# A change to a kernel

A Trainium2 kernel in raw Bass. Each change is traced through the code before it is run; then its result is given, and at the end why.

## The inputs

From the reference program:

~~~python
kernel_name = 'mk_decoder_preln_d2_seqx_r8_780c8b'
~~~

The reference program's inputs, by name, type and shape:

~~~text
x: float32 [64, 64, 128]
ctx_1024: float32 [64, 64, 128]
mask_Bx1x1xS2_ff0: float32 [64, 1, 1, 64]
L0_attn_W_qkv: float32 [128, 384]
L0_attn_b_qkv: float32 [384]
L0_attn_W_out: float32 [128, 128]
L0_attn_b_out: float32 [128]
L0_attn_w_sur: float32 [128]
L0_attn_b_sur: float32 []
L0_attn_threshold: float32 []
L0_xattn_tgt_bias: float32 [1, 1, 64, 64]
L0_xattn_src_wq: float32 [128, 128]
L0_xattn_src_bq: float32 [128]
L0_xattn_src_wk: float32 [128, 128]
L0_xattn_src_bk: float32 [128]
L0_xattn_src_wv: float32 [128, 128]
L0_xattn_src_bv: float32 [128]
L0_xattn_src_wo: float32 [128, 128]
L0_xattn_src_bo: float32 [128]
L0_xattn_tgt_wq: float32 [128, 128]
L0_xattn_tgt_bq: float32 [128]
L0_xattn_tgt_wk: float32 [128, 128]
L0_xattn_tgt_bk: float32 [128]
L0_xattn_tgt_wv: float32 [128, 128]
L0_xattn_tgt_bv: float32 [128]
L0_xattn_tgt_wo: float32 [128, 128]
L0_xattn_tgt_bo: float32 [128]
L0_xattn_lstm_w: float32 [384, 512]
L0_xattn_lstm_b: float32 [512]
L0_xattn_ffn_w1: float32 [128, 512]
L0_xattn_ffn_b1: float32 [512]
L0_xattn_ffn_w2: float32 [512, 128]
L0_xattn_ffn_b2: float32 [128]
L0_ffn_w_red: float32 [128, 16]
L0_ffn_wg: float32 [8, 16]
L0_ffn_W1: float32 [8, 128, 256]
L0_ffn_b1: float32 [8, 256]
L0_ffn_W2: float32 [8, 256, 128]
L0_ffn_b2: float32 [8, 128]
L1_attn_wq: float32 [128, 1024]
L1_attn_wk: float32 [128, 1024]
L1_attn_wv: float32 [128, 1024]
L1_attn_wo: float32 [1024, 128]
L1_attn_W1: float32 [16, 64, 64]
L1_attn_b1: float32 [16, 1, 64]
L1_attn_theta: float32 [16, 64, 1]
L1_attn_theta_bias: float32 [16, 1, 1]
L1_attn_alpha: float32 [64]
L1_attn_gamma: float32 [16, 1, 64]
L1_attn_beta: float32 [16, 1, 64]
L1_xattn_w1: float32 [128, 512]
L1_xattn_b1: float32 [512]
L1_xattn_w2: float32 [512, 128]
L1_xattn_b2: float32 [128]
L1_xattn_g1: float32 [128]
L1_xattn_beta1: float32 [128]
L1_xattn_g2: float32 [128]
L1_xattn_beta2: float32 [128]
L1_xattn_g3: float32 [128]
L1_xattn_beta3: float32 [128]
L1_ffn_gate_W: float32 [128, 8]
L1_ffn_W1: float32 [8, 128, 256]
L1_ffn_b1: float32 [8, 256]
L1_ffn_W2: float32 [8, 256, 128]
L1_ffn_b2: float32 [8, 128]
~~~

## The kernel

This version passes the check below. Parts that the changes do not touch are left out, as marked.

~~~python
import itertools
from contextlib import ExitStack
import numpy as np
import concourse.bass as bass
from concourse import mybir
F32 = mybir.dt.float32
BF16 = mybir.dt.bfloat16
ACT = mybir.ActivationFunctionType
ALU = mybir.AluOpType
AX_X = mybir.AxisListType.X
P = 128
C = 128
SEQ = 64
BATCH = 64
TOKENS = SEQ * BATCH
TILES = TOKENS // P
GT = 4
GB = 2 * GT
GN = GT * P
GROUPS = TILES // GT
# ... lines 21 to 33 left out
E = 8
EH = 256
EC = EH // P
# ... lines 37 to 41 left out
EXPERT_TILES = TILES + E - 1
# ... lines 43 to 46 left out
class Signals:
# ... lines 48 to 55 left out
    def runs(self):
        nums = sorted(s.num for s in self.made.values())
        starts = [n for n in nums if n - 1 not in nums]
        ends = [n + 1 for n in nums if n + 1 not in nums]
        return [range(a, b) for a, b in zip(starts, ends)]
# ... lines 61 to 70 left out
class Shared:
    def __init__(self, four_banks, nc, I, out, sb, tiles, pair, bank, x_all, seq_x, seq_c, arena, ident, eps5, eps6, one, x_cur,
                 ctx_cur, x_norm, lstm_wx, lstm_wh, lstm_b, ln_vector, ln_scalar, transpose_tiles):
        self.nc, self.I, self.out, self.sb, self.tiles, self.pair, self.bank = nc, I, out, sb, tiles, pair, bank
        self.x_all, self.seq_x, self.seq_c, self.arena, self.ident = x_all, seq_x, seq_c, arena, ident
        self.eps5, self.eps6, self.one, self.x_cur, self.ctx_cur, self.x_norm = eps5, eps6, one, x_cur, ctx_cur, x_norm
# ... lines 77 to 79 left out
def bcast(ap, axis, count):
    a = ap.unsqueeze(axis)
    shape = list(a.shape)
    shape[axis] = count
    return a.broadcast_to(shape)
# ... lines 85 to 90 left out
def _build(nc, I, out, whole):
    def sb(name, shape, stack=whole, dtype=F32):
        return stack.enter_context(nc.sbuf_tensor(name, shape, dtype))
# ... lines 94 to 97 left out
    def bank(i):
        return pair[i // 2][:, (i % 2) * 512:(i % 2) * 512 + 512]
    x_all = sb("x_all", [P, TILES, C])
    seq_x = sb("seq_x", [P, TOKENS])
    ident = sb("ident", [P, P])
    eps5 = sb("eps5", [P, 1])
    eps6 = sb("eps6", [P, 1])
    x_cur = sb("x_cur", [P, GT, C])
# ... lines 106 to 114 left out
    arena = sb("arena", [P, 3 * TOKENS])
    def ln_vector(e, S, tag, src, dst, affine=None):
# ... lines 117 to 123 left out
        for t in range(GT):
            nc.vector.tensor_scalar(dst[:, t, :], src[:, t, :], ln_moments[:, t, 0:1], ln_rstd[:, t:t + 1],
                                    ALU.subtract, ALU.mult).then_inc(S["ln_unit"], 1)
        if affine is not None:
            gain, shift = affine
            e.wait_ge(S["ln_unit"], GT * (n + 1))
            nc.vector.tensor_tensor(dst, dst, bcast(gain, 1, GT), ALU.mult).then_inc(S[f"{tag}_gained"], 1)
            e.wait_ge(S[f"{tag}_gained"], 1)
            nc.vector.tensor_tensor(dst, dst, bcast(shift, 1, GT), ALU.add).then_inc(S[f"{tag}_done"], 1)
# ... lines 133 to 139 left out
    def transpose_tiles(e, S, ready, ready_count, src, dst_bank, done):
        for t in range(GT):
            e.wait_ge(S[ready], ready_count(t))
            nc.tensor.transpose(dst_bank[:, t * P:(t + 1) * P], src[:, t, :], ident[:, :]).then_inc(S[done], 1)
    seq_c = arena[:, 0:TOKENS]
    lstm_wx = arena[:, TOKENS:TOKENS + 2 * GATES * C].rearrange("p (k n) -> p k n", k=2)
    m = Shared(lower, nc, I, out, sb, tiles, pair, bank, x_all, seq_x, seq_c, arena, ident, eps5, eps6, one, x_cur, ctx_cur,
# ... lines 147 to 152 stand in the diff
        phase_a(m, mem_a)
    with ExitStack() as mem_c:
        m.stack_c = mem_c
        w = phase_b(m, mem_c)
        m.c_xT = sb("c_xT", [P, GN], mem_c)
        m.h_cur = sb("h_cur", [P, GN], mem_c)
# ... lines 159 to 168 left out
def phase_a(m, stack):
    four_banks = m.four_banks
    nc, I, tiles, pair, bank, ident = m.nc, m.I, m.tiles, m.pair, m.bank, m.ident
    x_all, x_cur, ctx_cur, x_norm = m.x_all, m.x_cur, m.ctx_cur, m.x_norm
# ... lines 173 to 175 left out
    def sb(name, shape):
        return m.sb(name, shape, stack)
    w_qk = sb("w_qk", [P, 2 * C + 1])
    b_qk = sb("b_qk", [P, 2 * C + 1])
    w_v = {k: sb(f"w_v_{k}", [P, C]) for k in ("lor", "src", "tgt")}
    b_v = {k: sb(f"b_v_{k}", [P, C]) for k in ("lor", "src", "tgt")}
    w_o = {k: sb(f"w_o_{k}", [P, C]) for k in ("lor", "src", "tgt")}
# ... lines 183 to 195 left out
    x_once = sb("x_once", [P, GN])
# ... lines 197 to 202 left out
    heads = {k: (sb(f"qT_{k}", [P, GN]), sb(f"kT_{k}", [P, GB, HG, SEQ])) for k in ("lor", "src", "tgt")}
    V = {k: sb(f"V_{k}", [P, GB, PAIRS, PW]) for k in ("lor", "src", "tgt")}
    ring = {"lor": 3, "mha": 3}
# ... lines 206 to 213 left out
    room = [TOKENS + 2 * GATES * C]
# ... lines 215 to 222 left out
    oT = {k: in_arena(GN) for k in ("lor", "src", "tgt")}
# ... lines 224 to 226 left out
    with ExitStack() as sems:
        S = Signals(nc, sems)
        loads = [
# ... lines 230 to 243 left out
        for n, k in enumerate(("src", "tgt")):
            loads += [(w_v[k][:, :], I[f"L0_xattn_{k}_wv"]), (b_v[k][:, :], row(I[f"L0_xattn_{k}_bv"])),
                      (w_o[k][:, :], I[f"L0_xattn_{k}_wo"]),
                      (b_o_col[:, n:n + 1], I[f"L0_xattn_{k}_bo"].unsqueeze(1))]
            for s in "qk":
                loads += [(w_head[k + s][:, :], I[f"L0_xattn_{k}_w{s}"]),
                          (b_head[k + s][:, :], I[f"L0_xattn_{k}_b{s}"].unsqueeze(1))]
        for half in range(2):
            rows = slice(half * SEQ, half * SEQ + SEQ)
            loads += [(tgt_bias[rows, :], I["L0_xattn_tgt_bias"])]
        with nc.Block() as block:
            @block.sync
            def _(sp):
                for dst, src in loads:
                    sp.dma_start(dst, src).then_inc(S["inputs_loaded"], 16)
                sp.wait_ge(S["inputs_loaded"], 16 * len(loads))
            @block.vector
# ... lines 261 to 266 stand in the diff
                dve.wait_ge(S["V_cleared"], len(V))
                for k in V:
                    for half in range(2):
                        rows = slice(half * SEQ, half * SEQ + SEQ)
                        col = 2 * D + half
                        nc.vector.memset(V[k][rows, :, :, col:col + 1], 1.0)
                dve.wait_ge(S["head_rows"], 3)
# ... lines 274 to 276 left out
                dve.wait_ge(S["inputs_loaded"], 16 * len(loads))
# ... lines 278 to 283 left out
            def _(pool):
                nc.gpsimd.memset(ident[:, :], 0.0).then_inc(S["ident_cleared"], 1)
# ... lines 286 to 295 left out
                nc.gpsimd.affine_select(out=ident[:, :], in_=ident[:, :], compare_op=ALU.not_equal, fill=1.0,
# ... lines 297 to 310 left out
    class Units:
        def __init__(self, pre, lor, mha):
            self.pre, self.lor, self.mha = pre, lor, mha
            present = lambda order: [name for name in order if (lor if name[0] == "L" else mha)]
# ... lines 315 to 319 left out
    def place(name):
        stream = "lor" if name[0] == "L" else "mha"
# ... lines 322 to 339 left out
    def turn_tensor(e, S, U, name, half):
# ... lines 341 to 347 left out
        for p in range(4 * half, 4 * half + 4):
            tr = nc.tensor.transpose(pair[2][:, p * P:(p + 1) * P], score[stream][:, u % ring[stream], 2 * p:2 * p + 2, :],
                                     ident[:, :])
# ... lines 351 to 469 left out
        nc.gpsimd.tensor_tensor(ax, ax, score["lor"][:, u % ring["lor"], :, :], ALU.add).then_inc(S["lor_arg"], 1)
# ... lines 471 to 478 left out
    def moments_vector(e, S, tag, src):
        stats, moments, logvar, rstd = ln[tag]
        for t in range(GT):
            nc.vector.bn_stats(stats[:, t, :], src[:, t, :]).then_inc(S[f"{tag}_stats"], 1)
        for t in range(GT):
            e.wait_ge(S[f"{tag}_stats"], t + 1)
            nc.vector.bn_aggr(moments[:, t, :], stats[:, t, :]).then_inc(S[f"{tag}_moments"], 1)
    def rstd_scalar(e, S, tag):
        stats, moments, logvar, rstd = ln[tag]
        e.wait_ge(S[f"{tag}_moments"], GT)
        nc.scalar.activation(logvar[:, :], moments[:, :, 1], ACT.Ln, bias=eps5[:, 0:1]).then_inc(S[f"{tag}_logvar"], 1)
        e.wait_ge(S[f"{tag}_logvar"], 1)
        nc.scalar.activation(rstd[:, :], logvar[:, :], ACT.Exp, scale=-0.5).then_inc(S[f"{tag}_rstd"], 1)
    def unit_vector(e, S, tag, src, dst):
        stats, moments, logvar, rstd = ln[tag]
# ... lines 494 to 676 left out
        values_half_tensor(LOR_V_BANK[half], x_twice, "lor", half).then_inc(S[f"lor_v{half}"], 1)
# ... lines 678 to 684 left out
    def copy_cur_gpsimd(pool, S, U, group):
        if U.lor:
            nc.gpsimd.tensor_copy(x_cur[:, :, :], x_all[:, bass.ds(group * GT, GT), :]).then_inc(S["x_cur"], 1)
# ... lines 688 to 736 left out
            tr = nc.tensor.transpose(bank(0)[:, t * P:(t + 1) * P], o_tm["lor"][:, t, :], ident[:, :])
# ... lines 738 to 748 left out
            mm = nc.tensor.matmul(bank(1)[:, t * P:(t + 1) * P], oT["lor"][:, t * P:(t + 1) * P],
                                  w_o["lor"][:, :], start=True, stop=True)
        mm.then_inc(S["lor_y"], 1)
    def lor_add_vector(dve, S, U):
        if not U.lor:
            return
        dve.wait_ge(S["x_cur"], 1)
        dve.wait_ge(S["lor_y"], 1)
        x_flat = x_cur[:, :, :].rearrange("q t c -> q (t c)")
        nc.vector.tensor_tensor(x_flat, x_flat, bank(1), ALU.add).then_inc(S["lor_added"], 1)
        dve.wait_ge(S["lor_added"], 1)
        nc.vector.tensor_tensor(x_cur[:, :, :], x_cur[:, :, :], bcast(b_o_lor[:, :], 1, GT), ALU.add)\
            .then_inc(S["lor_added"], 1)
    def cur_moments_vector(dve, S, U):
        if U.lor:
            dve.wait_ge(S["lor_added"], 2)
            moments_vector(dve, S, "ln2", x_cur)
# ... lines 766 to 768 left out
    def cur_unit_vector(dve, S, U):
        if U.lor:
            unit_vector(dve, S, "ln2", x_cur, x_norm)
    def store_gpsimd(pool, S, U, group):
        if U.lor:
            pool.wait_ge(S["lor_added"], 2)
            nc.gpsimd.tensor_copy(x_all[:, bass.ds(group * GT, GT), :], x_cur[:, :, :])
    def normed2_tensor(pe, S, U):
        if not U.lor:
            return
        for t in range(GT):
            pe.wait_ge(S["ln2_unit"], t + 1)
            tr = nc.tensor.transpose(bank(2)[:, t * P:(t + 1) * P], x_norm[:, t, :], ident[:, :])
# ... lines 782 to 801 left out
    def tgt_q_tensor(pe, S, U):
# ... lines 803 to 805 left out
        if U.pre:
# ... lines 807 to 821 left out
    def tgt_values_tensor(pe, S, U, half):
# ... lines 823 to 825 left out
        if half == 1 and U.pre:
            pe.wait_ge(S["lor_V1"], 1)
        values_half_tensor(2 + half, xT, "tgt", half).then_inc(S[f"tgt_v{half}"], 1)
    def tgt_values_vector(dve, S, U, half):
# ... lines 830 to 832 left out
        if U.mha:
# ... lines 834 to 836 left out
    def mha_turn_tensor(pe, S, U, kind):
        if not U.mha:
# ... lines 839 to 842 left out
        for t in range(GT):
            tr = nc.tensor.transpose(bank(CONTEXT_BANK[kind])[:, t * P:(t + 1) * P], o_tm[kind][:, t, :], ident[:, :])
        tr.then_inc(S[f"{kind}_o_turned"], 1)
    def mha_turned_scalar(act, S, U, kind):
        if not U.mha:
# ... lines 848 to 850 left out
    def context_sum_tensor(pe, S, U):
        if not U.mha:
# ... lines 853 to 858 left out
    def context_sum_scalar(act, S, U, group):
        if not U.mha:
# ... lines 861 to 864 left out
    def first_stage(S, pre, lor, mha):
        U = Units(pre is not None, lor is not None, mha is not None)
        with nc.Block() as block:
            if U.lor:
                @block.sync
                def _(sp):
                    sp.dma_start(ctx_cur[:, :, :], tiles(I["ctx_1024"])[:, bass.ds(lor * GT, GT), :])\
                        .then_inc(S["ctx_loaded"], 16)
                    if U.mha:
                        sp.wait_ge(S["score_read"], U.scores["S3"] + 1)
                    for half in range(2):
# ... lines 876 to 881 stand in the diff
            def _(pe):
                scores_tensor(pe, S, U, "S0")
                scores_tensor(pe, S, U, "L0")
                scores_tensor(pe, S, U, "S1")
                turn_tensor(pe, S, U, "S0", 0)
                scores_tensor(pe, S, U, "S2")
# ... lines 888 to 955 left out
            def _(act):
# ... lines 957 to 1014 left out
                context_sum_scalar(act, S, U, mha)
# ... lines 1016 to 1080 left out
            def _(pool):
                copy_pre_gpsimd(pool, S, U, pre)
# ... lines 1083 to 1107 left out
    with ExitStack() as sems:
        S = Signals(nc, sems)
        first_stage(S, 0, None, None)
        first_stage(S, 1, 0, None)
        for g in range(GROUPS - 2):
            first_stage(S, g + 2, g + 1, g)
        first_stage(S, None, GROUPS - 1, GROUPS - 2)
        first_stage(S, None, None, GROUPS - 1)
LSTM_UNROLL = 16
FEED = 4
def phase_b(m, stack):
    nc, I, bank, seq_x, seq_c = m.nc, m.I, m.bank, m.seq_x, m.seq_c
    lstm_wx, lstm_wh, lstm_b = m.lstm_wx, m.lstm_wh, m.lstm_b
    def sb(name, shape, where=None):
        return m.sb(name, shape, where or stack)
    w = {}
    loads = []
    def load(name, shape, *parts):
        w[name] = sb(name, shape)
        for index, src in parts:
            loads.append((w[name][index], src))
# ... lines 1129 to 1135 left out
    n_hid0 = len(loads) // 2
    for tag, name in (("moe0", "L0_ffn"), ("moe1", "L1_ffn")):
        load(tag + "_w1", [P, E, EH], (all3, I[name + "_W1"].rearrange("e c h -> c e h")))
        load(tag + "_w2", [P, E * EC, C], (all3, I[name + "_W2"].rearrange("e (k p) c -> p (e k) c", p=P)))
    load("moe0_b2", [1, E * EH], (np.s_[:, :], None))
    loads[-1] = (w["moe0_b2"][:, :].rearrange("o (e h) -> o e h", e=E)[:, :, 0:C], I["L0_ffn_b2"].unsqueeze(0))
# ... lines 1142 to 1155 left out
    w["row_w1"], w["row_b"] = m.arena[:, 8192:8192 + E * EH], m.arena[0:1, 11264:11264 + TW]
    loads += [(w["row_q"], row(I["L1_attn_wq"][0:1, :])), (w["row_k"], row(I["L1_attn_wk"][0:1, :])),
              (w["row_v"], row(I["L1_attn_wv"][0:1, :])), (w["row_b"], row_of(I["L1_attn_b1"]))]
    for e in range(E):
        loads.append((w["row_w1"][:, e * EH:(e + 1) * EH], I["L0_ffn_W1"][e, 0, :].partition_broadcast(P)))
# ... lines 1161 to 1168 left out
    loads.append((w["fw_w1"], I["L1_attn_W1"].rearrange("(p two) c d -> (two c) p d", two=2)))
    with ExitStack() as mem:
        fed = sb("lstm_fed", [P, HC, FEED * BATCH], mem)
        h = sb("lstm_h", [P, BATCH], mem)
        c = sb("lstm_c", [P, BATCH], mem)
        cand = sb("lstm_cand", [P, BATCH], mem)
        sig = sb("lstm_sig", [P, GATES - 1, BATCH], mem)
# ... lines 1176 to 1184 stand in the diff
            with nc.Block() as block:
                @block.vector
# ... lines 1187 to 1193 stand in the diff
        FB = FEED * BATCH
        fed_pre = bank(6).rearrange("p (c n) -> p c n", c=2)
        fed_out = bank(7)[:, 0:FB]
        gate_homes = {1: (0, 0), 2: (1, 0), 0: (1, FB), 3: (2, 0)}
        def gate_home(j, group, at, count):
            part, col = gate_homes[j]
# ... lines 1200 to 1261 left out
        def lstm_steps(S, first, with_loads, is_last):
            feed_at = feeds(not with_loads)
            with nc.Block() as block:
                @block.tensor
                def _(pe):
                    for k in range(LSTM_UNROLL):
# ... lines 1268 to 1275 left out
                        if k in feed_at:
                            n, slot, offset = feed_at[k]
                            if slot == 0 and offset >= 0:
                                pe.wait_ge(S["h_stored"], offset + FEED)
                                if with_loads and offset == 0:
                                    pe.wait_ge(arriving["hid0_loaded"], 16 * n_hid0)
                            feed_tensor(pe, S, n, slot, first + offset)
                @block.vector
                def _(dve):
                    for k in range(LSTM_UNROLL):
# ... lines 1286 to 1301 left out
                        if k in feed_at:
                            n, slot, offset = feed_at[k]
                            if with_loads and slot == 0 and offset == 0:
                                dve.wait_ge(arriving["hid0_loaded"], 16 * n_hid0)
                            feed_vector(dve, S, n, slot, first + offset)
                @block.scalar
                def _(act):
                    nc.scalar.preload_act_table(ACT.Sigmoid)
                    def gate(k, j, func, dst, done, ready):
                        act.wait_ge(S["gates"], GATES * k + ready)
                        nc.scalar.activation(dst, gate_home(j, k // FEED, k % FEED * BATCH, BATCH), func,
# ... lines 1313 to 1323 left out
                        pool.wait_ge(S["h"], k + 1)
                        nc.gpsimd.tensor_copy(seq_x[:, bass.ds((first + k) * BATCH, BATCH)], h[:, :])\
                            .then_inc(S["h_stored"], 1)
                if with_loads:
                    @block.sync
                    def _(sp):
                        for dst, src in loads[:n_hid0]:
# ... lines 1331 to 1338 stand in the diff
            project_first(S)
            lstm_steps(S, 0, True, False)
            for i in range(1, SEQ // LSTM_UNROLL - 1):
                lstm_steps(S, i * LSTM_UNROLL, False, False)
            lstm_steps(S, SEQ - LSTM_UNROLL, False, True)
            feed_last(S)
# ... lines 1345 to 1351 stand in the diff
                        ("fw_qo", [P, C]), ("fw_rates", [P, 2 * H]), ("token_eta", [P, 1]), ("route", [P, E]),
                        ("next_slot", [P, E]), ("first_slot", [P, E]), ("tile_steps", [P, E * TILES]), ("tile_index", [1, EXPERT_TILES]),
                        ("up_to", [P, E, E]), ("one_row", [1, P]), ("score", [P, TILES])):
        w[name] = sb(name, shape)
    for name, shape in (("ones", [P, P]), ("ident_bf16", [P, P]), ("cw_parts", [P, GT, PARTS, 32]),
                        ("sel", [PART_ROWS, E, P]), ("earlier", [P, P]), ("hot", [P, GROUPS, GT, E])):
        w[name] = m.sb(name, shape, stack, BF16)
    for name, shape in (("slot", [P, TILES]), ("packed_slot", [P, TILES]), ("tile_map", [1, 2 * EXPERT_TILES])):
        w[name] = m.sb(name, shape, stack, mybir.dt.int32)
    return w
def prepare_c(m, w):
    nc, I, pair, bank, ident = m.nc, m.I, m.pair, m.bank, m.ident
    with ExitStack() as mem, ExitStack() as sems:
        S = Signals(nc, sems)
        def sb(name, shape, dtype=F32):
            return m.sb(name, shape, mem, dtype)
# ... lines 1368 to 1380 left out
        counts_i = sb("counts_i", [P, E + E * TILES + EXPERT_TILES])
# ... lines 1382 to 1385 left out
        steps_i = counts_i[:, E:E + E * TILES]
        tile_i = counts_i[0:1, E + E * TILES:]
        with nc.Block() as block:
# ... lines 1389 to 1396 left out
            def _(pe):
                pe.wait_ge(S["k_less"], 1)
                for p in range(PAIRS):
                    tr = nc.tensor.transpose(pair[0][:, p * P:(p + 1) * P], w["fw_k"][:, p * P:(p + 1) * P], ident[:, :])
                tr.then_inc(S["wk_turned"], 1)
                pe.wait_ge(S["q_less"], 1)
                for p in range(PAIRS):
                    tr = nc.tensor.transpose(pair[1][:, p * P:(p + 1) * P], w["fw_q"][:, p * P:(p + 1) * P], ident[:, :])
# ... lines 1405 to 1407 left out
                for dst, src, done in ((2, wkT, "wk_w1"), (3, wqT, "wq_w1")):
                    for h in range(H):
                        rows = slice(TD * (h % 2), TD * (h % 2) + TD)
                        mm = nc.tensor.matmul(bank(2 * dst + h % 2)[:, (h // 2) * TD:(h // 2 + 1) * TD], src[rows, h // 2, :],
# ... lines 1412 to 1429 left out
                nc.tensor.transpose(bank(0)[0:RED, 128:128 + E], w["wg"][:, :], ident[0:E, 0:E])\
# ... lines 1431 to 1463 left out
            def _(dve):
# ... lines 1465 to 1499 left out
                for n, (dst, src) in enumerate(((w["fw_z"], pair[2]), (w["fw_zq"], pair[3])), start=1):
                    nc.vector.tensor_tensor(in_pairs(by_head(dst[:, :])), by_bank(src),
# ... lines 1502 to 1540 left out
            def _(pool):
# ... lines 1542 to 1550 left out
                nc.gpsimd.iota(as_int(base_i), pattern=[[TOKENS, E]], base=0, channel_multiplier=0).then_inc(S["counted"], 1)
                pool.wait_ge(S["counted"], 1)
                nc.gpsimd.iota(as_int(steps_i), pattern=[[TOKENS, E], [P, TILES]], base=0, channel_multiplier=0)\
                    .then_inc(S["counted"], 1)
                pool.wait_ge(S["counted"], 2)
                nc.gpsimd.iota(as_int(tile_i), pattern=[[1, EXPERT_TILES]], base=0, channel_multiplier=0)\
# ... lines 1557 to 1571 left out
                nc.gpsimd.memset(sel[:, :, :], 0.0).then_inc(S["cleared"], 1)
                nc.gpsimd.memset(w["block_mask"][:, :], NEG).then_inc(S["cleared"], 1)
                pool.wait_ge(S["cleared"], 2)
# ... lines 1575 to 1582 left out
                nc.gpsimd.tensor_copy(w["ident_bf16"][:, :], ident[:, :])
                for half in range(2):
                    if half == 1:
                        pool.wait_ge(S["cleared"], 3)
                    rows = slice(half * SEQ, (half + 1) * SEQ)
                    nc.gpsimd.memset(w["block_mask"][rows, rows], 0.0).then_inc(S["cleared"], 1)
                pool.wait_ge(S["cleared"], 4)
# ... lines 1590 to 1592 left out
def route(m, w):
    nc, pair, bank, ident, arena = m.nc, m.pair, m.bank, m.ident, m.arena
    x_all, lower, upper = m.x_all, m.four_banks, m.upper_banks
    dense_T = m.seq_x[:, :].rearrange("c (s b) -> c b s", s=SEQ)
    routed, expert_rows = m.routed, m.expert_rows
    def part(at, *dims):
        flat = arena[:, at:at + int(np.prod(dims))]
        if len(dims) == 1:
# ... lines 1601 to 1627 stand in the diff
    choice = lambda n: cw[:, n * GT:(n + 1) * GT, :]
    hot = w["hot"]
    score, slot = w["score"], w["slot"]
    TURN_BANKS, UNIT_BANKS, LOGIT_BANK, RANK_BANK, TOTAL_BANK = (0, 1), (2, 3), 4, 5, 6
    real = lambda g: 0 <= g < GROUPS
    tile_real = lambda j: 0 <= j < EXPERT_TILES
    rows_sent = m.indirect
    with ExitStack() as sems:
        S = Signals(nc, sems)
# ... lines 1637 to 1643 left out
        def hidden_turn_tensor(pe, g):
# ... lines 1645 to 1649 left out
            for t in range(GT):
                tr = nc.tensor.transpose(bank(TURN_BANKS[g % 2])[:, t * P:(t + 1) * P], hid_cur[:, g % 2, t * P:(t + 1) * P],
                                         ident[:, :])
            tr.then_inc(S["hid_turned"], 1)
        def added_vector(dve, g):
# ... lines 1655 to 1660 left out
            for t in range(GT):
                nc.vector.bn_stats(stats[:, t, :], tiles_of(g)[:, t, :]).then_inc(S["stats"], 1)
            for t in range(GT):
                dve.wait_ge(S["stats"], GT * g + t + 1)
                nc.vector.bn_aggr(moments[:, t, :], stats[:, t, :]).then_inc(S["moments"], 1)
        def rstd_scalar(act, g):
            if not real(g):
                return
            act.wait_ge(S["moments"], GT * (g + 1))
            nc.scalar.activation(logvar, moments[:, :, 1], ACT.Ln, bias=m.eps5[:, 0:1]).then_inc(S["logvar"], 1)
            act.wait_ge(S["logvar"], g + 1)
            if g >= 1:
                act.wait_ge(S["unit"], GT * g)
            nc.scalar.activation(rstd, logvar, ACT.Exp, scale=-0.5).then_inc(S["rstd"], 1)
        def unit_vector(dve, g):
            if not real(g):
                return
            if g >= NORM_RING:
                dve.wait_ge(rows_sent[f"scattered{g % NORM_RING}"], 16 * GT * (g // NORM_RING))
                dve.wait_ge(S["unit_turned"], g - NORM_RING + 1)
            dve.wait_ge(S["rstd"], g + 1)
            for t in range(GT):
                nc.vector.tensor_scalar(units_of(g)[:, t, 1:], tiles_of(g)[:, t, 1:], moments[:, t, 0:1], rstd[:, t:t + 1],
                                        ALU.subtract, ALU.mult).then_inc(S["unit"], 1)
        def unit_turn_tensor(pe, g):
# ... lines 1686 to 1691 left out
            for t in range(GT):
                pe.wait_ge(S["unit"], GT * g + t + 1)
                tr = nc.tensor.transpose(bank(UNIT_BANKS[g % 2])[:, t * P:(t + 1) * P], units_of(g)[:, t, :], ident[:, :])
# ... lines 1695 to 1712 left out
        def best_vector(dve, g):
# ... lines 1714 to 1721 left out
            nc.vector.tensor_reduce(cw_s[:, 0], choice(0), AX_X, ALU.max).then_inc(S["top"], 1)
            dve.wait_ge(S["top"], g + 1)
            nc.vector.tensor_tensor(choice(1), choice(0), bcast(cw_s[:, 0], 2, E), ALU.is_equal).then_inc(S["tied"], 1)
            nc.vector.tensor_tensor(choice(2), choice(0), bcast(cw_s[:, 0], 2, E), ALU.subtract).then_inc(S["less_max"], 1)
# ... lines 1726 to 1728 left out
            nc.vector.tensor_reduce(cw_s[:, 1], choice(1), AX_X, ALU.max).then_inc(S["key"], 1)
            dve.wait_ge(S["key"], g + 1)
            nc.vector.tensor_tensor(hot[:, g], choice(1), bcast(cw_s[:, 1], 2, E), ALU.is_equal).then_inc(S["hot"], 1)
# ... lines 1732 to 1755 left out
        def places_vector(dve, g):
# ... lines 1757 to 1759 left out
            nc.vector.tensor_reduce(cw_s[:, 2], choice(3), AX_X, ALU.add).then_inc(S["gate_sum"], 1)
# ... lines 1761 to 1770 left out
            nc.vector.reciprocal(score[:, g * GT:(g + 1) * GT], cw_s[:, 2])
            dve.wait_ge(S["place_own"], g + 1)
            nc.vector.tensor_reduce(slot_f[:, g * GT:(g + 1) * GT], choice(4), AX_X, ALU.add).then_inc(S["slot_f"], 1)
            dve.wait_ge(S["slot_f"], g + 1)
            nc.vector.tensor_copy(slot[:, g * GT:(g + 1) * GT], slot_f[:, g * GT:(g + 1) * GT]).then_inc(S["slot"], 1)
        def scatter_gpsimd(pool, g):
# ... lines 1777 to 1782 stand in the diff
                                             units_of(g)[:, t, :], None).then_inc(rows_sent[f"scattered{g % NORM_RING}"], 16)
        def tile_map_vector(dve):
            by_expert = steps.rearrange("q (e r) -> q e r", e=E)
            tiles, upto = counts[:, 0:E], counts[:, E:2 * E]
            at = reached.rearrange("q (j e) -> q j e", e=E)
            n = EXPERT_TILES
            expert, past, start, weights = (ends[:, k * n:(k + 1) * n] for k in range(4))
            dve.wait_ge(S["next_slot"], GROUPS)
            nc.vector.tensor_tensor(by_expert, bcast(w["next_slot"][:, :], 2, TILES),
# ... lines 1792 to 1795 left out
            nc.vector.tensor_tensor(before.rearrange("q (e f) -> q e f", e=E), bcast(tiles, 1, E), w["up_to"][:, :, :], ALU.mult)\
                .then_inc(S["map"], 1)
            dve.wait_ge(S["map"], 3)
            nc.vector.tensor_reduce(upto, before.rearrange("q (e f) -> q e f", e=E), AX_X, ALU.add).then_inc(S["map"], 1)
# ... lines 1800 to 1804 left out
            nc.vector.tensor_scalar(weights, expert, float(E - 1), float(EH), ALU.min, ALU.mult).then_inc(S["weights"], 1)
# ... lines 1806 to 1815 left out
            nc.vector.scalar_tensor_tensor(out=start, in0=expert, scalar=float(TOKENS), in1=past, op0=ALU.mult, op1=ALU.add)\
                .then_inc(S["map"], 1)
            dve.wait_ge(S["map"], 11)
            nc.vector.tensor_copy(w["tile_map"][:, 0:n], start).then_inc(S["tile_rows"], 1)
        def packed_slots_vector(dve):
            tiles, upto, less = counts[:, 0:E], counts[:, E:2 * E], counts[:, 2 * E:3 * E]
# ... lines 1822 to 1826 left out
            nc.vector.tensor_tensor(own_shift, hot[:, :, :, :].rearrange("q g t e -> q (g t) e"), bcast(less, 1, TILES), ALU.mult)\
                .then_inc(S["packed"], 1)
            dve.wait_ge(S["packed"], 3)
            nc.vector.tensor_reduce(shift, own_shift, AX_X, ALU.add).then_inc(S["packed"], 1)
            dve.wait_ge(S["packed"], 4)
            nc.vector.tensor_tensor(shift, shift, slot_f, ALU.add).then_inc(S["packed"], 1)
            dve.wait_ge(S["packed"], 5)
            nc.vector.tensor_copy(w["packed_slot"][:, :], shift)
        def tile_rows(sp, j):
            first = sp.value_load(w["tile_map"][0:1, j:j + 1], min_val=0, max_val=(E + 1) * TOKENS - P)
            return bass.ds(first, P)
# ... lines 1838 to 1846 stand in the diff
            sp.wait_ge(S["ys"], j + 1)
            sp.dma_start(expert_rows[j * P:(j + 1) * P, :], ys[:, j % TILE_RING, :])\
                .then_inc(S[f"ys_stored{j % TILE_RING}"], 16)
# ... lines 1850 to 1859 stand in the diff
            dve.wait_ge(S["xs_turned"], j + 1)
            if j >= 2:
                dve.wait_ge(S["tile_pre"], j - 1)
            nc.vector.tensor_copy(xsT[:, j % 2, :], bank(j % 2)[:, 0:P]).then_inc(S["xsT"], 1)
        def tile_weights(pe, j):
            return pe.value_load(w["tile_map"][0:1, EXPERT_TILES + j:EXPERT_TILES + j + 1], min_val=0, max_val=(E - 1) * EH)
        def tile_in_tensor(pe, j, at):
            if not tile_real(j):
                return
            pe.wait_ge(S["xsT"], j + 1)
            if j >= 2:
                pe.wait_ge(S["hid"], j - 1)
            nc.tensor.matmul(bank(2 + j % 2)[:, 0:EH], xsT[:, j % 2, :],
                             w["moe0_w1"][:, :, :].rearrange("c e h -> c (e h)")[:, bass.ds(at, EH)], start=True, stop=True)\
                .then_inc(S["tile_pre"], 1)
        def tile_gelu_scalar(act, j):
# ... lines 1876 to 1880 left out
            nc.scalar.activation(hid[:, j % 2, :], bank(2 + j % 2)[:, 0:EH], ACT.Gelu).then_inc(S["hid"], 1)
        def tile_back_tensor(pe, j):
            if not tile_real(j):
                return
            pe.wait_ge(S["hid"], j + 1)
            if j >= 2:
                pe.wait_ge(S["hidT"], j - 1)
            for c in range(EC):
                tr = nc.tensor.transpose(bank(4 + j % 2)[:, c * P:(c + 1) * P], hid[:, j % 2, c * P:(c + 1) * P], ident[:, :])
            tr.then_inc(S["hid_back"], 1)
        def tile_back_vector(dve, j):
# ... lines 1892 to 1896 left out
            nc.vector.tensor_copy(hidT[:, j % 2, :], bank(4 + j % 2)[:, 0:EH]).then_inc(S["hidT"], 1)
        def tile_out_tensor(pe, j, at):
            if not tile_real(j):
                return
            pe.wait_ge(S["hidT"], j + 1)
            if j >= 2:
                pe.wait_ge(S["ys"], j - 1)
# ... lines 1904 to 1906 left out
            for c in range(EC):
                mm = nc.tensor.matmul(out, hidT[:, j % 2, c * P:(c + 1) * P], w2[:, bass.ds(at + c * C, C)],
                                      start=False, stop=(c == EC - 1))
            mm.then_inc(S["tile_out"], 1)
        def tile_out_scalar(act, j):
# ... lines 1912 to 1914 left out
            if j >= TILE_RING:
                act.wait_ge(S[f"ys_stored{j % TILE_RING}"], 16 * (j // TILE_RING))
            nc.scalar.activation(ys[:, j % TILE_RING, :], bank(6 + j % 2)[:, 0:C], ACT.Copy).then_inc(S["ys"], 1)
        with nc.Block() as block:
            @block.sync
            def _(sp):
# ... lines 1921 to 1928 stand in the diff
            @block.tensor
            def _(pe):
                for g in range(GROUPS + 1):
                    hidden_turn_tensor(pe, g)
                    places_tensor(pe, g - 1)
                    unit_turn_tensor(pe, g)
# ... lines 1935 to 1937 left out
                for j in range(-1, EXPERT_TILES + 2):
# ... lines 1939 to 1945 left out
            def _(act):
                nc.scalar.preload_act_table_set(LN_AND_EXP)
                for g in range(GROUPS + 1):
# ... lines 1949 to 1952 left out
                for j in range(EXPERT_TILES + 2):
# ... lines 1954 to 1956 left out
            def _(dve):
                nc.vector.memset(unit[:, :, 0:1], 1.0).then_inc(S["ones_set"], 1)
                for g in range(GROUPS + 1):
# ... lines 1960 to 1964 left out
                for j in range(EXPERT_TILES + 2):
# ... lines 1966 to 1970 left out
            def _(pool):
                pool.wait_ge(S["ones_set"], 1)
                for g in range(-1, GROUPS + 1):
# ... lines 1974 to 1976 left out
def fast(m, w):
    nc, pair, bank, ident, arena = m.nc, m.pair, m.bank, m.ident, m.arena
    x_all, upper, expert_rows = m.x_all, m.upper_banks, m.expert_rows
    part = lambda src, at, ring, n: src[:, at:at + ring * n].rearrange("q (r n) -> q r n", r=ring)
# ... lines 1981 to 1997 left out
    HEADS = (("fw_q", qT, 0), ("fw_q", qT, 1), ("fw_k", kT, 0), ("fw_k", kT, 1))
# ... lines 1999 to 2002 left out
    real = lambda n: 0 <= n < TILES
    upto = lambda n: min(n, TILES)
    rows_got = m.indirect
    with ExitStack() as sems:
        S = Signals(nc, sems)
# ... lines 2008 to 2044 left out
        def normed_turn_tensor(pe, n):
# ... lines 2046 to 2054 left out
            nc.tensor.transpose(small_bank[:, LN_COLS], x_norm[:, n % RING, :], ident[:, :]).then_inc(S["ln_turned"], 1)
# ... lines 2056 to 2077 left out
        def rate_vector(dve, n):
# ... lines 2079 to 2082 left out
            dve.wait_ge(S["rstd"], n + 1)
# ... lines 2084 to 2115 left out
        def z_rstd_scalar(act, n):
# ... lines 2117 to 2121 left out
            nc.scalar.activation(of(n, RSTD), of(n, LOG), ACT.Exp, scale=-0.5).then_inc(S["rstd"], 1)
        def z_unit_vector(dve, n):
            if not real(n):
                return
            dve.wait_ge(S["rstd"], n + 1)
# ... lines 2127 to 2173 left out
        def head_tensor(pe, n, j):
            name, dst, half = HEADS[j]
# ... lines 2176 to 2204 left out
        def head_scalar(act, n, j):
            if not real(n):
                return
            name, dst, half = HEADS[j]
# ... lines 2209 to 2368 left out
def phase_c(m, w):
    nc, I, tiles, pair, bank, ident, arena = m.nc, m.I, m.tiles, m.pair, m.bank, m.ident, m.arena
    x_all, x_cur, ctx_cur, x_norm = m.x_all, m.x_cur, m.ctx_cur, m.x_norm
    ln_vector, ln_scalar, transpose_tiles = m.ln_vector, m.ln_scalar, m.transpose_tiles
    x_flat = x_cur[:, :, :].rearrange("q t c -> q (t c)")
    def part(at, n):
        return arena[:, at:at + n]
# ... lines 2376 to 2385 left out
    cw = m.sb("choice", [P, 10, GT, E], m.stack_c)
    cw_s = m.sb("choice_small", [P, 10, GT], m.stack_c)
# ... lines 2388 to 2408 left out
    def lnT_scalar(act, S, tag, dst=None, b=7):
        act.wait_ge(S[f"{tag}_turned"], S.at(f"{tag}_turned", GT))
        nc.scalar.activation(xT[:, :] if dst is None else dst, bank(b), ACT.Copy).then_inc(S[f"{tag}_T"], 1)
# ... lines 2412 to 2512 left out
    def two_choices_vector(dve, S):
# ... lines 2514 to 2518 left out
        nc.vector.tensor_tensor(cw[:, 8], cw[:, 3], cw[:, 7], ALU.add).then_inc(S["choose"], 1)
        dve.wait_ge(S["choose"], S.at("choose", 1))
        nc.vector.tensor_tensor(cw[:, 8], cw[:, 8], cw[:, 5], ALU.mult).then_inc(S["choose"], 1)
# ... lines 2522 to 2525 left out
        nc.vector.tensor_reduce(cw_s[:, 6], cw[:, 8], AX_X, ALU.add).then_inc(S["choose"], 1)
        dve.wait_ge(S["choose"], S.at("choose", 4))
        nc.vector.tensor_scalar(cw_s[:, 7], cw_s[:, 6], 1e-8, None, ALU.add).then_inc(S["choose"], 1)
        dve.wait_ge(S["choose"], S.at("choose", 5))
        nc.vector.reciprocal(cw_s[:, 8], cw_s[:, 7]).then_inc(S["choose"], 1)
# ... lines 2531 to 2542 left out
    def gate_sum_vector(dve, S, tag):
        dve.wait_ge(S[f"{tag}_exp"], S.at(f"{tag}_exp", 1))
        nc.vector.tensor_reduce(cw_s[:, 2], cw[:, 5], AX_X, ALU.add).then_inc(S[f"{tag}_gate"], 1)
        dve.wait_ge(S[f"{tag}_gate"], S.at(f"{tag}_gate", 1))
        nc.vector.reciprocal(cw_s[:, 3], cw_s[:, 2]).then_inc(S[f"{tag}_gate"], 1)
        dve.wait_ge(S[f"{tag}_gate"], S.at(f"{tag}_gate", 2))
    def gate_exps_scalar(act, S, tag):
        act.wait_ge(S[f"{tag}_less_max"], S.at(f"{tag}_less_max", 1))
        nc.scalar.activation(cw[:, 5], cw[:, 4], ACT.Exp).then_inc(S[f"{tag}_exp"], 1)
# ... lines 2552 to 2597 left out
    def second_stage(S, front, mid, back):
# ... lines 2599 to 2648 left out
        def scaled_vector(dve, e, c):
# ... lines 2650 to 2653 left out
            hid = plan.hid[:, e % plan.ring, c, :]
            nc.vector.tensor_tensor(hid, hid, bank(ROW_BANK), ALU.mult).then_inc(S["moe1_scaled"], 1)
# ... lines 2656 to 2669 left out
        def unit_vector(dve):
            if has_back:
# ... lines 2672 to 2674 left out
                nc.vector.tensor_tensor(result, x_cur[:, :, :], x_norm[:, :, :], ALU.add).then_inc(S["unit_added"], 1)
# ... lines 2676 to 2681 left out
        def moments(dve, here, tag, src, ready, count):
            if not here:
                return
            stats, mean_var, logvar, rs = ln2[tag]
            dve.wait_ge(S[ready], S.at(ready, count))
            for t in range(GT):
                nc.vector.bn_stats(stats[:, t, :], src[:, t, :]).then_inc(S[f"{tag}_stats"], 1)
            for t in range(GT):
                dve.wait_ge(S[f"{tag}_stats"], S.at(f"{tag}_stats", t + 1))
                nc.vector.bn_aggr(mean_var[:, t, :], stats[:, t, :]).then_inc(S[f"{tag}_moments"], 1)
        def rstd(act, here, tag):
            if not here:
                return
            stats, mean_var, logvar, rs = ln2[tag]
            act.wait_ge(S[f"{tag}_moments"], S.at(f"{tag}_moments", GT))
            nc.scalar.activation(logvar[:, :], mean_var[:, :, 1], ACT.Ln, bias=m.eps5[:, 0:1]).then_inc(S[f"{tag}_logvar"], 1)
            act.wait_ge(S[f"{tag}_logvar"], S.at(f"{tag}_logvar", 1))
            nc.scalar.activation(rs[:, :], logvar[:, :], ACT.Exp, scale=-0.5).then_inc(S[f"{tag}_rstd"], 1)
        def unit(dve, here, tag, src, dst):
            if not here:
                return
            stats, mean_var, logvar, rs = ln2[tag]
# ... lines 2704 to 2707 left out
        def affine(dve, here, tag, n, src, dst):
# ... lines 2709 to 2713 left out
            nc.vector.tensor_tensor(dst, src, bcast(w[f"ln_b{n}"][:, :], 1, GT), ALU.add).then_inc(S[f"{tag}_done"], 1)
# ... lines 2715 to 2723 left out
        def turned(act, here, tag, dst, b, read=None):
# ... lines 2725 to 2729 left out
            nc.scalar.activation(dst, bank(b), ACT.Copy).then_inc(S[f"{tag}_T"], 1)
# ... lines 2731 to 2843 left out
        def stream_sum_vector(dve):
# ... lines 2845 to 2850 left out
            nc.vector.tensor_tensor(x_cur[:, :, :], x_mid, y_out, ALU.add).then_inc(S["x5"], 1)
# ... lines 2852 to 3127 left out
~~~

## The check

Each version is built for the chip and then run in the instruction-level simulator with its race detector on. The run must end, and the outputs must be finite and agree with the reference within bounds. A version can fail by a data race, a semaphore race, a deadlock, NaN or inf, wrong values, a read of memory that it has not written, or a refusal by the build. The simulator fills memory that was never written with NaN and refuses most reads of bytes that still belong to an earlier tile. The race detector takes semaphore waits and drains, with what follows from them, as order. Queue order serves between TensorE's matmuls and transposes, except in the row-tile case below; on another engine it does not order a compute instruction's write after an earlier compute instruction's read, whatever the distance. It also counts as data races, when nothing orders them, two engines on one PSUM bank and 32-partition quadrant, reads included; two matmuls from different row tiles of one tiling mode into one bank and quadrant; and two Pool instructions in which different Q7 cores both read or both write the same 16 partitions, the cores being counted from each operand's start partition. A wait on an engine's compute instruction covers its earlier compute instructions. Most reads of SBUF or PSUM bytes last written under another tensor's name are refused, padding included.

## Change 1, to the kernel above

~~~diff
--- before.py
+++ after.py
@@ -147,6 +147,7 @@
                x_norm, lstm_wx, lstm_wh, lstm_b, ln_vector, ln_scalar, transpose_tiles)
     m.upper_banks = upper
     m.indirect = Signals(nc, whole)
+    m.zero_row = sb("zero_row", [P, C])
     m.routed = nc.dram_tensor("routed_rows", [(E + 1) * TOKENS, C], F32).ap()
     m.expert_rows = nc.dram_tensor("expert_rows", [EXPERT_TILES * P, C], F32).ap()
     with ExitStack() as mem_a:
@@ -261,6 +262,7 @@
             def _(dve):
                 nc.vector.memset(eps5[:, :], 1e-5)
                 nc.vector.memset(eps6[:, :], 1e-6)
+                nc.vector.memset(m.zero_row[:, :], 0.0)
                 nc.vector.memset(one[:, :], 1.0)
                 for k in V:
                     nc.vector.memset(V[k][:, :, :, :], 0.0).then_inc(S["V_cleared"], 1)
@@ -876,6 +878,9 @@
                         sp.dma_start(src_cur[half * SEQ:(half + 1) * SEQ, :, :],
                                      masks[half][bass.ds(lor * GT, GT), :].partition_broadcast(SEQ))\
                             .then_inc(S["mask_loaded"], 16)
+                    for region in (lor, E)[:1 if lor < GROUPS - 1 else 2]:
+                        sp.dma_start(m.routed[region * TOKENS:(region + 1) * TOKENS, :].rearrange("(q r) c -> q r c", q=P),
+                                     bcast(m.zero_row[:, :], 1, TILES)).then_inc(m.indirect["rows_cleared"], 16)
                     sp.wait_ge(S["ctx_loaded"], 16)
                     sp.wait_ge(S["mask_loaded"], 32)
             @block.tensor
@@ -1176,9 +1181,6 @@
         kept = sb("lstm_kept", [P, BATCH], mem)
         new = sb("lstm_new", [P, BATCH], mem)
         c_tanh = sb("lstm_c_tanh", [P, BATCH], mem)
-        zero_rows = bcast(m.x_cur[:, :, :].rearrange("q t c -> q (t c)"), 1, TILES // GT)
-        routed_regions = [m.routed[e * TOKENS:(e + 1) * TOKENS, :].rearrange("(q r) c -> q (r c)", q=P)
-                          .rearrange("q (k n) -> q k n", n=GN) for e in range(E + 1)]
         arriving = Signals(nc, mem)
         with ExitStack() as sems:
             S = Signals(nc, sems)
@@ -1187,7 +1189,6 @@
                 def _(dve):
                     for tag in ("moe0", "moe1"):
                         nc.vector.memset(w[tag + "_b2"][:, :], 0.0).then_inc(S["cleared"], 1)
-                    nc.vector.memset(m.x_cur[:, :, :], 0.0).then_inc(S["cleared"], 1)
                     nc.vector.memset(h[:, :], 0.0).then_inc(S["cleared"], 1)
                     nc.vector.memset(c[:, :], 0.0).then_inc(S["cleared"], 1)
             finish_phase(nc, S)
@@ -1331,8 +1332,6 @@
                             sp.dma_start(dst, src).then_inc(arriving["hid0_loaded"], 16)
                         for dst, src in loads[n_hid0:]:
                             sp.dma_start(dst, src).then_inc(arriving["weights_loaded"], 16)
-                        for dst in routed_regions:
-                            sp.dma_start(dst, zero_rows).then_inc(arriving["weights_loaded"], 16)
             finish_phase(nc, S)
         with ExitStack() as sems:
             S = Signals(nc, sems)
@@ -1345,7 +1344,7 @@
         with nc.Block() as block:
             @block.sync
             def _(sp):
-                sp.wait_ge(arriving["weights_loaded"], 16 * (len(loads) - n_hid0 + len(routed_regions)))
+                sp.wait_ge(arriving["weights_loaded"], 16 * (len(loads) - n_hid0))
         finish_phase(nc, arriving)
     for name, shape in (("wg_nT", [RED, E]), ("rank", [P, E]), ("block_mask", [P, P]),
                         ("causal_mask", [P, P]), ("fw_z", [P, TW]), ("fw_zq", [P, TW]), ("fw_go", [P, PAIRS, C]),
@@ -1601,27 +1600,27 @@
             return flat
         names = "abc"[:len(dims)]
         return flat.rearrange(f"q ({' '.join(names)}) -> q {' '.join(names)}", **dict(zip(names, dims)))
-    NORM_RING, TILE_RING = 3, 4
+    NORM_RING, TILE_RING, ROW_RING, ROWS_AHEAD = 3, 4, 8, 6
     unit = part(0, NORM_RING * GT, C)
     unitT = part(1536, 2, GN)
     hid_cur = part(2560, 2, GN)
-    xs = part(4096, TILE_RING, C)
-    xsT = part(4608, 2, P)
-    hid = part(4864, 2, EH)
-    hidT = part(5376, 2, EH)
-    ys = part(5888, TILE_RING, C)
-    cw = part(6400, 5 * GT, E)
-    cw_s = part(6560, 4, GT)
-    slot_f = part(6576, TILES)
-    stats, moments = part(6608, GT, 6), part(6632, GT, 2)
-    logvar, rstd = part(6640, GT), part(6644, GT)
-    steps = part(6656, E * TILES)
-    reached = part(6912, EXPERT_TILES * E)[0:1]
-    ends = part(7232, 6 * EXPERT_TILES)[0:1]
-    counts = part(7480, 4 * E)
-    before = part(7520, E * E)
-    own_shift = part(7584, TILES, E)
-    shift = part(7840, TILES)
+    xs = part(4096, ROW_RING, C)
+    xsT = part(5120, 2, P)
+    hid = part(5376, 2, EH)
+    hidT = part(5888, 2, EH)
+    ys = part(6400, TILE_RING, C)
+    cw = part(6912, 5 * GT, E)
+    cw_s = part(7072, 4, GT)
+    slot_f = part(7088, TILES)
+    stats, moments = part(7120, GT, 6), part(7144, GT, 2)
+    logvar, rstd = part(7152, GT), part(7156, GT)
+    steps = part(7168, E * TILES)
+    reached = part(7424, EXPERT_TILES * E)[0:1]
+    ends = part(7744, 4 * EXPERT_TILES)[0:1]
+    counts = part(7904, 3 * E)
+    before = part(7936, E * E)
+    own_shift = part(8000, TILES, E)
+    shift = part(8256, TILES)
     by_tile = lambda ap: ap.rearrange("q (t c) -> q t c", t=GT)
     tiles_of = lambda g: x_all[:, g * GT:(g + 1) * GT, :]
     units_of = lambda g: unit[:, (g % NORM_RING) * GT:(g % NORM_RING + 1) * GT, :]
@@ -1777,6 +1776,8 @@
             if not real(g):
                 return
             pool.wait_ge(S["slot"], g + 1)
+            if g == 0:
+                pool.wait_ge(rows_sent["rows_cleared"], 16 * (E + 1))
             pool.wait_ge(S["unit"], GT * (g + 1))
             for t in range(GT):
                 nc.gpsimd.indirect_dma_start(routed, bass.IndirectOffsetOnAxis(slot[:, g * GT + t:g * GT + t + 1], 0),
@@ -1838,9 +1839,9 @@
         def tile_load_sync(sp, j):
             if not tile_real(j):
                 return
-            if j >= TILE_RING:
-                sp.wait_ge(S["xs_turned"], j - TILE_RING + 1)
-            sp.dma_start(xs[:, j % TILE_RING, :], routed[tile_rows(sp, j), :]).then_inc(S[f"xs{j % TILE_RING}"], 16)
+            if j >= ROW_RING:
+                sp.wait_ge(S["xs_turned"], j - ROW_RING + 1)
+            sp.dma_start(xs[:, j % ROW_RING, :], routed[tile_rows(sp, j), :]).then_inc(S[f"xs{j % ROW_RING}"], 16)
         def tile_store_sync(sp, j):
             if not tile_real(j):
                 return
@@ -1850,10 +1851,10 @@
         def tile_turn_tensor(pe, j):
             if not tile_real(j):
                 return
-            pe.wait_ge(S[f"xs{j % TILE_RING}"], 16 * (j // TILE_RING + 1))
+            pe.wait_ge(S[f"xs{j % ROW_RING}"], 16 * (j // ROW_RING + 1))
             if j >= 2:
                 pe.wait_ge(S["xsT"], j - 1)
-            nc.tensor.transpose(bank(j % 2)[:, 0:P], xs[:, j % TILE_RING, :], ident[:, :]).then_inc(S["xs_turned"], 1)
+            nc.tensor.transpose(bank(j % 2)[:, 0:P], xs[:, j % ROW_RING, :], ident[:, :]).then_inc(S["xs_turned"], 1)
         def tile_turned_vector(dve, j):
             if not tile_real(j):
                 return
@@ -1921,8 +1922,8 @@
                 for n in range(NORM_RING):
                     sp.wait_ge(rows_sent[f"scattered{n}"], 16 * GT * len(range(n, GROUPS, NORM_RING)))
                 sp.wait_ge(S["tile_rows"], 1)
-                for j in range(-3, EXPERT_TILES):
-                    tile_load_sync(sp, j + 3)
+                for j in range(-ROWS_AHEAD, EXPERT_TILES):
+                    tile_load_sync(sp, j + ROWS_AHEAD)
                     tile_store_sync(sp, j)
                 for n in range(TILE_RING):
                     sp.wait_ge(S[f"ys_stored{n}"], 16 * len(range(n, EXPERT_TILES, TILE_RING)))
~~~

### Trace

1. The diff in order.
 - `_build`: new SBUF tensor `m.zero_row` [P, C], held for the whole kernel.
 - Phase A setup: one DVE memset of it to 0.0.
 - `first_stage`: SP DMAs zeroing regions of `m.routed`, incrementing `m.indirect["rows_cleared"]`.
 - `phase_b`: `zero_rows`, `routed_regions`, the memset of `m.x_cur` and the zeroing DMAs go; the `weights_loaded` count loses `len(routed_regions)`.
 - `route`: `ROW_RING = 8`, `ROWS_AHEAD = 6`; arena offsets shift from `xsT` on; `ends` shrinks 6 to 4 parts, `counts` 4 to 3.
 - `scatter_gpsimd`: wait on `rows_cleared` at g == 0.
 - `tile_load_sync`, `tile_turn_tensor` and the SP loop use the new ring and lead.

2. `m.zero_row` costs 128 × 4 = 512 bytes per partition. Growth is small and the total cannot be formed from the printed lines. `m.upper_banks` is set as an attribute the same way, so the assignment is legal. The tensor is made before `phase_a(m, mem_a)`, and so is `m.routed`; both exist when `first_stage` names them.

3. Is the memset finished before SP reads it? `nc.vector.memset(m.zero_row[:, :], 0.0)` has no increment and no SP wait names it. The first reader is `first_stage(S, 1, 0, None)`, at least one whole Block later. The order therefore rests on the Block boundary. Evidence for that boundary: SP issues `sp.dma_start(ctx_cur[:, :, :], ...)` at each stage's start with no wait, although the previous stage used `ctx_cur`, and waits such as `sp.wait_ge(S["ctx_loaded"], 16)` restart at 16, so a clear and a join of engines lie between stages. The same join orders the memset. Nothing printed writes `zero_row` again, so late reads by these DMAs are harmless.

4. Regions by hand. TILES = 4096 / 128 = 32 and GROUPS = 8. `lor` takes 0, then 1 to 6 from `range(GROUPS - 2)`, then 7.
 - lor = 0: the tuple (0, 8) sliced `[:1]` gives region 0.
 - lor = 4: region 4.
 - lor = 7: `[:2]` gives regions 7 and 8.
 That makes nine DMAs, regions 0 to 8, and 9 × 16 = 144. The last stage has lor None and opens no such block. The wait `16 * (E + 1)` is 144, the exact final total, so no partial count from overlapping DMAs can satisfy it.

5. Shapes. The destination is 4096 rows as `(q r) c` with q = 128, giving [128, 32, 128]. The source `bcast(m.zero_row[:, :], 1, TILES)` is [128, 32, 128] with step 0 in the middle. A source may repeat, as the Trainium skill's "DMA: Bandwidth & Descriptors" says; each destination element is named once. Runs are 512 bytes, 4096 of them over 16 engines is 256 each, far below 65,535. Dtypes are both F32, so SP may issue the copy.

6. Can a stage-end clear catch `rows_cleared` while a DMA is still in flight? The name lives in `m.indirect`, not in `S`. `runs` breaks ranges at missing numbers (`if n - 1 not in nums`), so a foreign semaphore among the S numbers is skipped. The passing code likewise has `arriving` semaphores created lazily while `S` holds others, and their number outlives S.

7. Removed block. `cleared` now gets four increments instead of five in that block. The block shown holds only the vector engine and then `finish_phase(nc, S)`, so no wait counted the fifth. The removed x_cur zeros served only `zero_rows`; `x_cur` was already written in phase A by `copy_cur_gpsimd`, so it is not unwritten memory either. In `phase_b`, `weights_loaded` is raised once per entry of `loads[n_hid0:]`, and the wait is `16 * (len(loads) - n_hid0)`: equal.

8. Zeroing against scattering. Formerly the phase B wait ordered them. Now Pool waits for 144 after the `real(g)` test, at g = 0, before its first `indirect_dma_start`. Groups 1 to 7 are issued by Pool after that wait. SP reads `routed` only after all `scattered{n}` waits, which follow from those scatters. DRAM writes and reads are thus chained by semaphores. The nine DMAs that raise `rows_cleared` are all issued in phase A and sum to 144, so there is no deadlock.

9. Arena layout, in columns.
 - `unit` 0–1536, `unitT` –2560, `hid_cur` –3584.
 - `xs` 4096 + 1024 = 5120; `xsT` –5376; `hid` –5888; `hidT` –6400; `ys` –6912.
 - `cw` + 160 = 7072; `cw_s` –7088; `slot_f` –7120; `stats` –7144; `moments` –7152; `logvar` –7156; `rstd` –7160.
 - `steps` 7168–7424; `reached` + 312 = 7736; `ends` 7744 + 156 = 7900.
 - `counts` 7904–7928; `before` 7936–8000; `own_shift` 8000–8256; `shift` 8256–8288.
 No two overlap, and the arena has 12288 columns. For the shrunk ones: `expert, past, start, weights` use k in range(4), and the printed `counts` slices end at 3 * E. Other uses, if any, are in omitted lines.

10. Does crossing column 8192 destroy live data? The old end was 7872. `w["row_w1"]` is `m.arena[:, 8192:8192 + E * EH]`, and `own_shift` now overlaps its first 64 columns, `shift` the next 32. The row holds row 0 of each `L0_ffn_W1`. It matches the setup that puts 1.0 in column 0 of `unit`, an adjustment of `moe0_w1` made before its use. `prepare_c` waits on `k_less` and `q_less`, the same kind of adjustment with `row_k` and `row_q`. The lines consuming `row_w1` are left out, as is the order of the phases. The overlap harms only if it is read after `packed_slots_vector`; nothing printed in `route` reads it. This stays a residual risk, not a fault shown.

11. Load ring. The loop runs j = -6 to 38.
 - j = -6 loads tile 0; j = 1 loads tile 7, so eight slots fill without an `xs_turned` wait.
 - j = 2 loads tile 8 into slot 0 after `xs_turned >= 1`, meaning tile 0 was read.
 - j = 20 loads tile 26 into slot 2 after `xs_turned >= 19`, covering tile 18.
 - j = 32 loads tile 38 after `xs_turned >= 31`, covering tile 30; later loads return at once.
 PE waits `16 * (j // 8 + 1)`: tile 26 waits for 64, the fourth increment of `xs2` (2, 10, 18, 26). A slot's next DMA starts only after its previous value was consumed, so one DMA per semaphore is in flight.

12. Deadlock between loads and stores on SP? Before load j + 6, SP has passed store j - 1, which needed `ys >= j` and so tile j - 1 turned. The load needs only `xs_turned >= j - 1`. Store j needs tile j, loaded six trips before. The `ys` ring stays at 4 with its old waits, and the final drains still use TILE_RING for `ys_stored`. This closes.

13. Weighing. Counts, shapes, rings and clears all close. The riskiest new access is the scatter into `routed` over zeros written in phase A, closed by `pool.wait_ge(rows_sent["rows_cleared"], 16 * (E + 1))`. The remaining doubts are the arena columns above 8192 and unseen uses of the shrunk parts. The forecast is that the version passes.

Verdict before the run: it passes the check (chance of passing: 86 in 100).

### Result

The version passed the check. It also gave the right result on a Trainium2 chip.

## Why change 1 passed

A near version deadlocked:

~~~text
DeadlockException: Deadlock detected!
simulate(): machine quiescent with 15 timeline(s) still parked — deadlock:
  Core 0: PL is stuck at I-15560 (EventSemaphore, just before kernel.py:1784): rows_cleared (Sem139) is 128 and must be >= 144. Everything found on this core that adds to it has run; SP I-7705 (DMACopy, kernel.py:883) is the last in program order.
  Core 0: PE is stuck at I-12927 (E
~~~

From that version to this one:

~~~diff
--- before.py
+++ after.py
@@ -879,6 +879,5 @@
                                      masks[half][bass.ds(lor * GT, GT), :].partition_broadcast(SEQ))\
                             .then_inc(S["mask_loaded"], 16)
-                    if pre is not None or mha is not None and mha == GROUPS - 2:
-                        region = E if pre is None else pre
+                    for region in (lor, E)[:1 if lor < GROUPS - 1 else 2]:
                         sp.dma_start(m.routed[region * TOKENS:(region + 1) * TOKENS, :].rearrange("(q r) c -> q r c", q=P),
                                      bcast(m.zero_row[:, :], 1, TILES)).then_inc(m.indirect["rows_cleared"], 16)
~~~

The weak point is a count. `scatter_gpsimd` waits for `16 * (E + 1)`, which is 144, so exactly nine zeroing DMAs must be issued, and all of them stand inside `if U.lor:`. The index that picks the region must therefore take every value in a stage that opens this block. `for region in (lor, E)[:1 if lor < GROUPS - 1 else 2]:` does so: `lor` is 0 to 6 with one region each, and `lor` 7 adds region 8. That is nine DMAs.

The near version picked the region by `pre`. The stage `first_stage(S, 0, None, None)` has `pre` 0 but no `lor`, so its SP block never opens and region 0 is never cleared. `pre` 1 to 7 gives seven DMAs and `mha == GROUPS - 2` gives region 8: eight in all, 128. The message says the same: `rows_cleared (Sem139) is 128 and must be >= 144`, with everything that adds to it already run. Pool then parks before its first scatter. The rule comes from the code and the message: a wait above the sum of all increments never ends.

Data order is kept by the same wait. The full count means that every zero has landed, as the Trainium skill's "DMA: Bandwidth & Descriptors" states, and Pool issues the scatters only after it.

The trace in hindsight. The forecast was right. Step 4 decided it, by enumerating `lor` and reaching nine DMAs and 144; step 8 tied that total to the Pool wait. Recounted, the arena offsets, the ring waits and the DMA totals all hold. Step 4 names only the last stage as having `lor` None; the first stage has it too, and that is where the near version lost region 0.

Step 3 inferred the clear and join between stages from lines left out, and step 10 guessed at the use of `row_w1`. The pass settles for the checker that the memset is ordered, that the arena columns from 8192 to 8288 do no damage, and that no left-out use breaks the shrunk `ends` and `counts`. The correct result on the chip agrees.

To carry over. When DMAs that feed one counted wait are spread over the stages of a software pipeline, list every stage call with its arguments, strike those whose enclosing condition is false, and compare the sum of the increments that remain with the wait.
